# A change to a kernel

A Trainium2 kernel in raw Bass. Each change is traced through the code before it is run; then its result is given, and at the end why.

## The inputs

The reference program's inputs, by name, type and shape:

~~~text
L0_attn_x: float32 [2, 512, 512]
L0_attn_w_q: float32 [512, 512]
L0_attn_w_k: float32 [512, 512]
L0_attn_w_v: float32 [512, 512]
L0_attn_w_o: float32 [512, 512]
L0_ffn_gate_w: float32 [1376, 512]
L0_ffn_up_w: float32 [1376, 512]
L0_ffn_down_w: float32 [512, 1376]
L0_ffn_gate_scale: float32 []
L0_ffn_up_scale: float32 []
L0_ffn_down_scale: float32 []
L1_attn_in_proj_w: float32 [18560, 512]
L1_attn_conv_w: float32 [10240, 1, 4]
L1_attn_conv_b: float32 [10240]
L1_attn_dt_bias: float32 [128]
L1_attn_A_log: float32 [128]
L1_attn_D: float32 [128]
L1_attn_norm_w: float32 [8192]
L1_attn_out_w: float32 [512, 8192]
L1_ffn_lora_A: float32 [8, 16, 512]
L1_ffn_lora_B: float32 [8, 512, 16]
L1_ffn_W: float32 [512, 512]
L1_ffn_bias: float32 [512]
L1_ffn_lora_weights: float32 [8]
~~~

## The kernel

This version passes the check below. Parts that the changes do not touch are left out, as marked.

~~~python
from contextlib import ExitStack
import concourse.bass as bass
import numpy as np
from concourse import mybir
F32 = mybir.dt.float32
F32R = mybir.dt.float32r
ALU = mybir.AluOpType
ACT = mybir.ActivationFunctionType
AX = mybir.AxisListType
P = 128
B, L, D = 2, 512, 512
T = B * L
KT = D // P
NH, DK = 32, 16
HQ = 4
NQUAD = NH // HQ * B
# ... lines 17 to 23 left out
FF = 1376
FT = -(-FF // P)
# ... lines 26 to 30 left out
NTOK = T // CS
NC = L // CS
HU = 8
CU = HU * HP // P
# ... lines 35 to 37 left out
ENTRIES = ["B", "C", "g0", "x0", "x1", "g1", "x2", "x3", "g2", "turn B", "g3", "products",
# ... lines 39 to 55 left out
def after(eng, sem, value):
    if not isinstance(value, int) or value > 0:
        eng.wait_ge(sem, value)
class FeedMarks:
    def __init__(self, nc, ctx, name, raw_slots):
        self.arrived = [ctx.enter_context(nc.semaphore(f"{name}_arrived{s}")) for s in range(raw_slots)]
        self.hi_done = ctx.enter_context(nc.semaphore(f"{name}_hi_done"))
        self.lo_done = ctx.enter_context(nc.semaphore(f"{name}_lo_done"))
class Feed:
    def __init__(self, nc, ctx, name, slots, raw_slots, used, side="left", home=None, marks=None, halves=None):
        self.slots, self.raw_slots, self.used = slots, raw_slots, used
        self.begun = 0
        self.raw = home
        if home is None:
            self.raw = ctx.enter_context(nc.sbuf_tensor(f"{name}_raw", [P, raw_slots, 512], F32, side=side))
        if halves is None:
            halves = [ctx.enter_context(nc.sbuf_tensor(f"{name}_{n}", [P, slots, 512], F32R, side=side))
                      for n in ("hi", "lo")]
        self.hi, self.lo = halves
        marks = FeedMarks(nc, ctx, name, raw_slots) if marks is None else marks
        self.arrived, self.hi_done, self.lo_done = marks.arrived, marks.hi_done, marks.lo_done
# ... lines 77 to 110 left out
def product(pe, out, whi, wlo, xhi, xlo, start, stop):
    pe.matmul(out, wlo, xhi, start=start, stop=False)
# ... lines 113 to 120 stand in the diff
                  "shift_done normed turned hi_done lo_done").split())
        self.x_in = [sem(f"x_in{t}") for t in range(NTOK)]
        sb = lambda n, s: ctx.enter_context(nc.sbuf_tensor(f"ln0_{n}", s, F32))
        self.stats = sb("stats", [P, NTOK, 6])
        self.mv = sb("mean_var", [P, NTOK, 2])
        self.rs = sb("rstd", [P, NTOK])
        self.shift = sb("shift", [P, NTOK])
        self.c, self.x_load, self.x, self.xhi, self.xlo, self.slots = c, x_load, x, xhi, xlo, slots
# ... lines 129 to 142 left out
    def load(self, sp):
        for t in range(NTOK):
            sp.dma_start(self.x[:, t, :], self.x_load[self.tokens(t), :]).then_inc(self.x_in[t], 16)
    def load_vectors(self, sp):
        sp.dma_start(self.c.vec[:], self.c.vec_dram).then_inc(self.vec_in, 16)
# ... lines 148 to 165 left out
    def high(self, act, t):
        act.wait_ge(self.turned, t + 1)
        act.activation(self.xhi[:, :, self.tokens(t)], self.slot(t), ACT.Copy).then_inc(self.hi_done, 1)
    def scalar(self, act, feed):
        for t in range(NTOK + 3):
            if t >= 3:
                self.high(act, t - 3)
            if 1 <= t <= NTOK:
                self.normalise(act, t - 1)
            if t < NTOK:
                self.root(act, t)
            if 3 <= t < 3 + feed.begun:
                feed.split_hi(act, 0, t - 3, 0)
# ... lines 179 to 189 left out
    def low(self, dve, t):
        dve.wait_ge(self.hi_done, t + 1)
        dve.tensor_tensor(self.xlo[:, :, self.tokens(t)], self.slot(t),
                          self.xhi[:, :, self.tokens(t)].bitcast(F32), ALU.subtract).then_inc(self.lo_done, 1)
    def vector(self, dve):
        dve.memset(self.c.eps[:], LN_EPS).then_inc(self.eps_ready, 1)
        for t in range(NTOK + 3):
            if 1 <= t <= NTOK:
                self.scalars(dve, t - 1)
            if t < NTOK:
                self.moments(dve, t)
            if t >= 3:
                self.low(dve, t - 3)
def over_partitions(rows):
    return rows.rearrange("g t -> (g t)").rearrange("(p k) -> p k", p=P)
class Hidden:
    def __init__(self, nc, ctx, h, qs, ks):
        sem = lambda n: ctx.enter_context(nc.semaphore(f"hid_{n}"))
        self.hi_done, self.lo_done = sem("hi_done"), sem("lo_done")
        self.h = h
        part = lambda x: x[:].rearrange("p n j t -> p n (j t)")
        self.hi, self.lo = part(qs), part(ks)
    def high(self, act, k):
        act.activation(self.hi[:, k % 2, :], self.h[:, k, :], ACT.Copy).then_inc(self.hi_done, 1)
    def low(self, dve, k):
        dve.wait_ge(self.hi_done, k + 1)
# ... lines 216 to 223 stand in the diff
        self.stacked = [sem(f"stacked{i}") for i in range(NB)]
        self.qs, self.ks = qs, ks
        self.vs = sb("vs", [P, 2, NC, HQ, 32])
        self.v = sb("v", [P, NTOK, D])
        self.neg_hi, self.neg_lo = sem("neg_hi"), sem("neg_lo")
        self.max_in = [sem(f"max_in{i}") for i in range(NB)]
        self.nmh = sb("nmh", [HQ * 4, 2, P], F32R)
        self.nml = sb("nml", [HQ * 4, 2, P], F32R)
        self.mx = sb("mx", [P, 2, HQ * 4])
        self.nm = sb("nm", [P, 2, HQ * 4])
    def clear(self, pool):
        pool.memset(self.ks[:].bitcast(F32), 1.0).then_inc(self.cleared, 1)
# ... lines 236 to 247 left out
    def row_step(self, pe, rows, it, i, u, deep):
        n = it * NB + i
        if u == 0:
            pe.wait_ge(self.stacked[i], (it + 1) * 12 * 16)
        after(pe, self.max_done, n * 8 + (u - deep + 1))
        qt = u % 4
        for half in range(2):
            at = slice(half * HALF, half * HALF + KSTACK)
            mm = pe.matmul(rows[:, u % deep, half, :], self.qs[at, i, u // 4, qt * P:(qt + 1) * P],
                           self.ks[at, i, u // 4, :], start=True, stop=True)
        mm.then_inc(self.row_sum, 1)
# ... lines 259 to 284 left out
    def neg_max(self, sp, it, i):
        n = it * NB + i
        sp.wait_ge(self.neg_lo, n + 1)
        for r, src in ((0, self.nmh), (1, self.nml)):
            for half in range(2):
                at = half * HALF + KSTACK + r
                sp.dma_start(self.qs[at:at + 1, i, :, :].bitcast(F32)
                             .rearrange("o j (q t) -> o (j q) t", q=4),
                             src[half * 8:half * 8 + 8, i % 2, :].bitcast(F32)).then_inc(self.max_in[i], 16)
    def negate(self, dve, it, i):
        n = it * NB + i
        dve.wait_ge(self.max_done, n * 8 + 8)
# ... lines 297 to 305 stand in the diff
        qk_hi = ctx.enter_context(nc.sbuf_tensor("qk_hi", [P, NR, T], F32R))
# ... lines 307 to 327 stand in the diff
                    sp.dma_start(c.qk_dram[part, n % 2 * KT + n // 2], src[:, n % NR, :].bitcast(F32)
                                 ).then_inc(parts_out[n % NR], 16)
            norm.load(sp)
            feed.begin_load(sp)
            norm.load_vectors(sp)
            for n in range(3 * KT):
                if n >= feed.begun:
                    feed.load(sp, w, W_QKV + n, 0, n)
                if n >= S + 2:
                    parts(n - S - 2)
            for s in parts_out[0:2]:
                sp.wait_ge(s, 32)
            sp.wait_ge(st.cleared, 2)
            for i, n in enumerate(range(3 * KT - S - 2, nqk)):
                st.stack(sp, c, 0, i)
                parts(n)
# ... lines 344 to 354 stand in the diff
                    pe.wait_ge(feed.lo_done, n + 1)
                    if n >= 3:
                        pe.wait_ge(qk_l, n - 2)
                for k in ks:
                    mm = product(pe, ps[:, n % 3, b, :], feed.hi[:, s, k * P:(k + 1) * P],
                                 feed.lo[:, s, k * P:(k + 1) * P], xhi[:, k, b * L:(b + 1) * L],
                                 xlo[:, k, b * L:(b + 1) * L], k == 0, k == KT - 1)
                if b == B - 1:
                    mm.then_inc(tile_done, 1)
            for t in range(NTOK - 2):
                norm.turn(pe, t)
            pe.wait_ge(norm.lo_done, NC)
            half(0, 0, range(KT // 2))
            norm.turn(pe, NTOK - 2)
            half(0, 0, range(KT // 2, KT))
            norm.turn(pe, NTOK - 1)
            half(1, 0)
            pe.wait_ge(norm.lo_done, NTOK)
            half(0, 1)
            half(1, 1)
# ... lines 375 to 386 stand in the diff
                                 k == 0, k == KT - 1)
# ... lines 388 to 399 stand in the diff
                act.activation(qk_hi[:, n % NR, :], ps[:, n % 3, :, :].rearrange("p b t -> p (b t)"),
                               ACT.Copy, scale=scale[n]).then_inc(qk_h, 1)
            norm.scalar(act, feed)
            for n in range(3 * KT):
                if n >= feed.begun:
                    feed.split_hi(act, 0, n, n // feed.raw_slots)
                if n >= S:
                    hi(n - S)
            for t in range(NTOK):
                act.wait_ge(v_sum, t + 1)
                act.activation(v[:, t, :], pv[:, t % 2, :], ACT.Copy).then_inc(v_out, 1)
# ... lines 411 to 418 stand in the diff
                                         scale[n], qk_hi[:, n % NR, :].bitcast(F32),
                                         ALU.mult, ALU.subtract).then_inc(qk_l, 1)
            norm.vector(dve)
            dve.wait_ge(feed.lo_done, feed.begun)
            for n in range(3 * KT):
                if n >= feed.begun:
                    feed.split_lo(dve, 0, n)
                if n >= S:
                    lo(n - S)
            for i in range(2):
                for u in range(8):
                    st.maximum(dve, ps, 0, i, u, 2)
# ... lines 431 to 436 stand in the diff
        for k in (1, 0):
# ... lines 438 to 446 stand in the diff
        half_done, tanh_done, evac_done, scale_set = map(sem, "half_done tanh_done evac_done scale_set".split())
        key_sum, stacked, qs, ks, vs, v = st.key_sum, st.stacked, st.qs, st.ks, st.vs, st.v
        neg_hi, neg_lo, max_in = st.neg_hi, st.neg_lo, st.max_in
        sb = lambda n, s, d=F32: ctx.enter_context(nc.sbuf_tensor(f"att_{n}", s, d))
        pt = sb("pt", [P, 2, HQ, L])
        scales = sb("scales", [P, 3])
        rows = ctx.enter_context(nc.psum_tensor("att_rows", [P, 1, 2, L], F32))
        keys = ctx.enter_context(nc.psum_tensor("att_keys", [P, 2, L], F32))
# ... lines 455 to 461 stand in the diff
            return 2 * (FT - PER * (NIT - 1)) if last else 2 * PER
# ... lines 463 to 469 left out
        def sweep(eng, body):
            body(0, False)
            with eng.Fori(1, NIT - 1) as it:
                body(it, False)
# ... lines 474 to 481 stand in the diff
                src = v[:, i % 2 * NC:(i % 2 + 1) * NC, bass.ds(it * P + i // 2 * 64, 64)]
                pool.tensor_copy(vs[:, i % 2, :, :, 0:DK],
                                 src.rearrange("p t (h d) -> p t h d", h=HQ)).then_inc(v_staged, 1)
            def body(it, last):
                for i in range(NB):
                    stage(it, i)
                    for k in range(8):
# ... lines 489 to 497 stand in the diff
            def weights(it, i, last):
                for k in range(8):
                    for nn, half in ended(i * 8 + k, last):
                        if half == 0:
                            feed.load(sp, w, W_FFN + tile(it, nn + 5), it * (2 * PER), nn + 5)
            def body(it, last):
                for i in range(NB):
                    if not isinstance(it, int) or it > 0 or i > 0:
                        st.neg_max(sp, it, i)
                    if not (last and i >= 1):
                        st.stack(sp, c, *step(it, i, 3))
                    if i > 0:
                        out(it, i - 1)
                        weights(it, i - 1, last)
                    elif not isinstance(it, int) or it > 0:
                        out(it - 1, NB - 1)
                        weights(it - 1, NB - 1, False)
            for n in range(feed.begun, 5):
# ... lines 516 to 523 stand in the diff
                    pe.wait_ge(max_in[i], (it + 1) * 4 * 16)
                after(pe, exp_done, n * 16 + (u - 1))
                kt, j = u // HQ, PAIRED[u % HQ]
                at = slice(j // 2 * HALF, j // 2 * HALF + KSTACK + 2)
                pe.matmul(keys[:, u % 2, :], ks[at, i, j % 2, kt * P:(kt + 1) * P],
                          qs[at, i, j % 2, :], start=True, stop=True).then_inc(key_sum, 1)
            def pv(it, i, kt):
# ... lines 531 to 539 left out
            def gate_up(it, m):
# ... lines 541 to 550 left out
                if k == KT - 1 and p == 2:
                    mm.then_inc(half_done if b == 0 else tile_done, 1)
            def body(it, last):
                for i in range(NB):
                    for k in range(8):
# ... lines 556 to 559 left out
                        if k == 1 and not (last and i == NB - 1):
                            st.turn(pe, c, ptr, *step(it, i, 1))
                        if k == 0 and i > 0:
                            pv(it, i - 1, NC - 1)
                        elif k == 0 and (not isinstance(it, int) or it > 0):
                            pv(it - 1, NB - 1, NC - 1)
                        if k in (2, 4, 6):
# ... lines 567 to 576 stand in the diff
                if i >= 2:
                    dve.wait_ge(out_moved[i % 2], (it * 2 + 1) * 8 * 16)
                elif not isinstance(it, int) or it > 0:
                    dve.wait_ge(out_moved[i % 2], it * 2 * 8 * 16)
                dve.tensor_copy(oe[:, i % 2, :], pvs[:]).then_inc(out_copied, 1)
            def inner(it, nn, b):
                n = tile(it, nn)
                dst = h[:, bass.ds(it * PER + nn // 2, 1), b * L:(b + 1) * L].rearrange("p j t -> p (j t)")
                if nn % 2 == 0:
                    dve.wait_ge(tanh_done, it * (2 * PER) + (nn + b + 1))
                    dve.scalar_tensor_tensor(dst, dst, 1.0, gu[:, b, :], ALU.add, ALU.mult).then_inc(evac_done, 1)
                else:
                    dve.wait_ge(half_done if b == 0 else tile_done, n + 1)
                    dve.wait_ge(evac_done, n * 2 + (b - 1))
                    dve.scalar_tensor_tensor(dst, gu[:, b, :], scales[:, 1:2], dst, ALU.mult, ALU.mult
                                             ).then_inc(evac_done, 1)
            def body(it, last):
                for i in range(NB):
                    for k in range(8):
# ... lines 596 to 602 left out
                        if k == 3 and not (last and i == NB - 1):
                            st.low(dve, ptr, *step(it, i, 1))
                        if k == 7 and not (last and i >= NB - 2):
                            st.negate(dve, *step(it, i, 2))
                        for nn, b in ended(kk - 1, last) if kk else ():
                            inner(it, nn, b)
                        if last and i == NB - 1 and k in (4, 5):
# ... lines 610 to 615 stand in the diff
            dve.wait_ge(scale_set, 2)
            dve.tensor_tensor(scales[:, 1:2], scales[:, 0:1], scales[:, 2:3], ALU.mult).then_inc(scale_set, 1)
# ... lines 618 to 625 stand in the diff
                act.wait_ge(key_sum, n * 16 + (u + 1))
                after(act, pv_step, n * NC + (kt - 1))
                act.activation(pt[:, kt % 2, PAIRED[u % HQ], :], keys[:, u % 2, :], ACT.Exp).then_inc(exp_done, 1)
            def gate(it, nn, b):
                n = tile(it, nn)
                act.wait_ge(half_done if b == 0 else tile_done, n + 1)
                dst = h[:, bass.ds(it * PER + nn // 2, 1), b * L:(b + 1) * L].rearrange("p j t -> p (j t)")
                act.activation(dst, gu[:, b, :], ACT.Tanh, scale=scales[:, 0:1]).then_inc(tanh_done, 1)
            def events(it, kk, last):
                for nn, b in ended(kk, last):
                    if nn % 2 == 0:
# ... lines 637 to 642 stand in the diff
                    for u in range(16):
                        exps(it, i, u)
# ... lines 645 to 647 left out
                        if last and i == NB - 1 and u in (6, 8):
                            act.wait_ge(key_sum, NQUAD * 16 - 2 * 16)
                            hid.high(act, u // 2 - 3)
                        if u == 4 and not (last and i == NB - 1):
# ... lines 652 to 659 stand in the diff
         stats_done, var_done, std_done, rstd_done, scaled, turned, hi_done, lo_done, x_turned, x_copied) = map(
            sem, ("recip normed a_hi_done a_lo_done o_hi_done x_in summed added "
                  "stats_done var_done std_done rstd_done scaled turned hi_done lo_done x_turned x_copied").split())
        att_in = [sem(f"att_in{k}") for k in range(2)]
        x_out = [sem(f"x_out{k}") for k in range(2)]
        sb = lambda n, s, d=F32: ctx.enter_context(nc.sbuf_tensor(f"down_{n}", s, d))
        h_hi, h_lo = hid.hi, hid.lo
# ... lines 667 to 677 left out
        ps = ctx.enter_context(nc.psum_tensor("down_ps", [P, NTOK, D], F32))
        FIRST = 2 * FT
        OUT = FIRST + FT
# ... lines 681 to 687 stand in the diff
                for part in range(2):
                    sp.dma_start(parts(k)[:, part, :], c.att_dram[part, k * P:(k + 1) * P, :]
                                 ).then_inc(att_in[k % 2], 16)
# ... lines 691 to 701 stand in the diff
                    ssm_feed.begin_load(sp)
            sp.wait_ge(a_lo_done, KT)
            sp.wait_ge(h_lo_done, 4)
            sp.dma_start(x1, c.x_rows.rearrange("(n p) d -> p n d", p=P)).then_inc(x_in, 16)
            for t in range(NTOK):
                sp.wait_ge(x_copied, t + 1)
                sp.dma_start(c.x1_dram[:, :, tokens(t)], xt[:, t % 2, :, :]).then_inc(x_out[t % 2], 16)
        def tensor(pe, dt_tile, first_tile):
            for k in range(FT):
                n = FIRST + k
                pe.wait_ge(feed.lo_done, n + 1)
# ... lines 713 to 718 stand in the diff
            def turn_norm(t):
                pe.wait_ge(scaled, t + 1)
# ... lines 721 to 748 left out
        def scalar(act):
            def h_high(k):
                act.wait_ge(tile_done, FIRST + k - 1)
# ... lines 752 to 772 left out
            def high(t):
                act.wait_ge(turned, t + 1)
                act.activation(xhi[:, :, tokens(t)], turned_tile(t), ACT.Copy).then_inc(hi_done, 1)
# ... lines 776 to 788 left out
        def vector(dve):
# ... lines 790 to 813 left out
            def add(t):
# ... lines 815 to 817 left out
                dve.tensor_tensor(x1[:, t, :], x1[:, t, :], ps[:, t, :], ALU.add).then_inc(added, 1)
# ... lines 819 to 840 left out
        def gpsimd(pool):
            for n in range(FIRST + 2, OUT):
                feed.split_lo(pool, 0, n)
            for k in range(KT):
                n = OUT + k
                pool.wait_ge(o_hi_done, k + 1)
                pool.tensor_tensor(o_lo[:, k, :], feed.raw[:, n % feed.raw_slots, :], o_hi[:, k, :].bitcast(F32),
                                   ALU.subtract).then_inc(feed.lo_done, 1)
            dt_feed.begin_lo(pool)
            ssm_feed.begin_lo(pool)
        self.sync, self.tensor, self.scalar, self.vector, self.gpsimd = sync, tensor, scalar, vector, gpsimd
        self.first_tokens = lambda pe: pe.wait_ge(lo_done, NTOK // B)
        self.all_tokens = lambda pe: pe.wait_ge(lo_done, NTOK)
        self.bank_free = lambda pe, bank: pe.wait_ge(x_copied, bank + 1)
        def sums_written(eng):
# ... lines 856 to 862 stand in the diff
         seg_done, exp_done, cecl_done, st_done, y_done, states_done, decayed,
         state_done, t2_done, g_done, sq_done, sqa_done, sqs_done, cb_sum, cb_done,
         bt_turned, bt_done, c_copied, var_sum, var_done, var_out) = map(
            sem, (
# ... lines 867 to 870 left out
        dt_act, dt_dve, dt_turned, dt_copied, cum_out, par_out = map(
            sem, "dt_act dt_dve dt_turned dt_copied cum_out par_out".split())
        pre_done = sem("pre_done")
        rms_in, rms_sum, rms_std, rms_inv, rms_out = map(sem, "rms_in rms_sum rms_std rms_inv rms_out".split())
        cum_in = [sem(f"cum_in{i}") for i in range(2)]
# ... lines 876 to 881 stand in the diff
        gt = sb("gt", [P, 2, CU, T])
# ... lines 883 to 921 left out
        FIRST = ENTRIES.index("x4")
# ... lines 923 to 1010 left out
        o.tiles_done = lambda eng: eng.wait_ge(tile_done, after_tiles)
        o.unit0_gated = lambda eng: eng.wait_ge(g_done, G * NS - NTOK)
        o.unit0_summed = lambda eng: eng.wait_ge(t2_done, G * NS - NTOK)
        o.unit1_gated = lambda eng: eng.wait_ge(g_done, G * NS)
        o.unit1_summed = lambda eng, early=0: eng.wait_ge(t2_done, G * NS - early)
        o.scores_read = lambda eng: eng.wait_ge(y_done, G * NS)
        o.weights_split = lambda eng: eng.wait_ge(feed.lo_done, G * GT + NPRE + 1)
        o.base_copied = lambda eng: eng.wait_ge(pre_done, KT)
        o.squares_copied = lambda eng: eng.wait_ge(var_done, 2 * G)
        o.turn_read = lambda eng: eng.wait_ge(xp_done, G * NS)
        o.rstd_written = lambda eng: eng.wait_ge(rms_out, 16)
        o.squares_written = lambda eng: eng.wait_ge(var_out, 2 * G * B * 16)
        def groups_written(eng, groups):
            for q in g_out:
                eng.wait_ge(q, groups * (NS // 2) * 16)
        o.groups_written = groups_written
        out = Output(nc, ctx, c, w, marks, o, x_out)
        block = ctx.enter_context(nc.Block())
# ... lines 1029 to 1032 left out
        def _(sp):
# ... lines 1034 to 1037 left out
            def sums(g, s):
                arrays = 2 if s % NC > 0 else 1
                after(sp, seg_done, g * NS + (s - 1))
                after(sp, cecl_done, g * NCA + (carry(s - 1) if s > 0 else -1))
                src = c.cum_dram[s % NTOK, 0:arrays, bass.ds(g * (2 * HU) + s // NTOK * HU, HU), :]
                sp.dma_start(cumb[:, s % 2, 0:arrays, :, :], src.partition_broadcast(P)).then_inc(cum_in[s % 2], 16)
# ... lines 1044 to 1055 left out
            def squares_out(g, unit):
                sp.wait_ge(var_done, g * 2 + (unit + 1))
# ... lines 1058 to 1063 stand in the diff
                    weight((0, e))
                if e == 8:
                    down.sums_written(sp)
# ... lines 1067 to 1084 left out
            def body(g, last):
                for s in range(NS):
# ... lines 1087 to 1101 left out
                    if last and s == 8:
                        sp.wait_ge(var_out, 2 * (G - 1) * B * 16)
# ... lines 1104 to 1121 left out
        def _(pe):
# ... lines 1123 to 1135 left out
            def entry(g, e, batches=range(B)):
# ... lines 1137 to 1139 left out
                if is_tile(e):
# ... lines 1141 to 1148 left out
                    if batches[-1] == B - 1:
                        mm.then_inc(tile_done, 1)
# ... lines 1151 to 1213 left out
            def dt_product(pe, b):
                down.bank_free(pe, B + b)
                if b == 0:
                    pe.wait_ge(dt_feed.lo_done, 1)
                    down.first_tokens(pe)
                for k in range(KT):
                    mm = product(pe, pp[:, 1, b, :], dt_feed.hi[:, 0, k * P:(k + 1) * P],
                                 dt_feed.lo[:, 0, k * P:(k + 1) * P], xhi[:, k, b * L:(b + 1) * L],
                                 xlo[:, k, b * L:(b + 1) * L], k == 0, k == KT - 1)
                if b == B - 1:
                    mm.then_inc(dt_tile, 1)
# ... lines 1225 to 1230 stand in the diff
            first_tile(pe, 1)
            for e in range(1, FIRST):
# ... lines 1233 to 1269 left out
        def _(act):
# ... lines 1271 to 1273 left out
            def first_tap(g, e):
                g, e = place(g, e)
                act.wait_ge(tile_done, g * GT + (rank(e, is_tile) + 1))
# ... lines 1277 to 1284 left out
            def copy_pre(i):
                act.wait_ge(tile_done, G * GT + (i + 1))
# ... lines 1287 to 1294 left out
            def silu(g, e):
# ... lines 1296 to 1300 left out
                else:
                    act.wait_ge(tile_done, g * GT + (rank(e, is_tile) + 1))
# ... lines 1303 to 1330 left out
            def copy_squares(k, unit):
                act.wait_ge(var_sum, k + 1)
                act.activation(sqs[0:32 * B, unit, 0:L], p_state[0:32 * B, :], ACT.Copy).then_inc(var_done, 1)
            def lora_high():
                act.wait_ge(dt_dve, 6 + NTOK)
                act.wait_ge(tile_done, G * GT + LORA + 1)
# ... lines 1337 to 1342 stand in the diff
            act.activation(e_, z, ACT.Abs).then_inc(dt_act, 1)
            act.wait_ge(dt_act, 2)
# ... lines 1345 to 1412 left out
        def _(dve):
# ... lines 1414 to 1489 left out
            def lora_low():
                for b in range(B):
# ... lines 1492 to 1497 stand in the diff
            for e in range(FIRST):
                if e == DT_SUM:
# ... lines 1500 to 1510 left out
                    dve.tensor_scalar(lc[:], c.vec[:, V_LORA:V_LORA + 1], 2.0, None, ALU.mult).then_inc(dt_dve, 1)
# ... lines 1512 to 1554 left out
        def _(pool):
# ... lines 1556 to 1593 left out
                pool.tensor_tensor(sqs[:, s // NTOK, t * CS:(t + 1) * CS], sq[:, 0, :], sq[:, 1, :], ALU.add
                                   ).then_inc(sqs_done, 1)
# ... lines 1596 to 1601 stand in the diff
            for r in range(feed.begun, rank(FIRST, is_tile) + AHEAD):
                low((0, r))
# ... lines 1604 to 1627 left out
class OutMarks:
    def __init__(self, nc, ctx):
        sem = lambda n: ctx.enter_context(nc.semaphore(f"out_{n}"))
        (self.tile_done, self.sq_in, self.eps_set, self.std, self.rstd, self.rstd_out, self.rstd_in, self.x_in,
         self.scaled, self.g_hi_done, self.g_lo_done, self.added, self.stored, self.sq_sum,
         self.base_added, self.rest_in, self.sums_done, self.lora_hi, self.lora_lo) = several = [sem(n) for n in (
            "tile_done sq_in eps_set std rstd rstd_out rstd_in x_in scaled g_hi_done g_lo_done added stored "
            "sq_sum base_added rest_in sums_done lora_hi lora_lo").split()]
        self.g_in = [sem(f"g_in{i}") for i in range(4)]
        self.feed = FeedMarks(nc, ctx, "out", 4)
        self.cleared = [*several, *self.g_in, *self.feed.arrived, self.feed.hi_done, self.feed.lo_done]
class OutHomes:
    pass
class Output:
    NR, NQ, NB = 4, 2, 2 * CU
    def __init__(self, nc, ctx, c, w, m, homes, x_out):
        self.c, self.w, self.m, self.o, self.x_out = c, w, m, homes, x_out
        self.feed = Feed(nc, ctx, "out", 4, 4, m.tile_done, home=homes.raw, marks=m.feed, halves=(homes.hi, homes.lo))
        sb = lambda n, s: ctx.enter_context(nc.sbuf_tensor(f"out_{n}", s, F32))
        self.sums = sb("sums", [P, T // P])
        self.halves = sb("halves", [P, 2, T // P])
        self.eps = sb("eps", [P, 1])
    def load_w(self, sp, n):
        self.feed.load(sp, self.w, W_OUT + NPRE + 1 + n, 0, n)
    def load_g(self, sp, n):
        after(sp, self.m.scaled, n - self.NR + 1)
        sp.dma_start(self.o.graw[n % self.NR], self.c.g_dram[n]).then_inc(self.m.g_in[n % self.NR], 16)
# ... lines 1655 to 1666 left out
    def sync(self, sp, squares_out):
# ... lines 1668 to 1671 left out
        for n in range(G * NB):
# ... lines 1673 to 1688 left out
            if n == NB:
                sp.wait_ge(m.rstd, 1)
                sp.dma_start(over_partitions(c.rs_dram[G - 1:G]), self.sums[:]).then_inc(m.rstd_out, 16)
# ... lines 1692 to 1697 left out
        for k, _, cols in o.pairs:
            done += 1
            sp.wait_ge(m.added, done)
            sp.dma_start(self.x_out[k * P:(k + 1) * P, cols], o.x[:, k, cols]).then_inc(m.stored, 16)
        sp.wait_ge(m.stored, done * 16)
    def tensor(self, pe, last_squares):
        m, o, NB, NQ, feed = self.m, self.o, self.NB, self.NQ, self.feed
# ... lines 1705 to 1715 left out
        pe.wait_ge(m.lora_lo, B)
# ... lines 1717 to 1725 left out
        for n in range(G * NB):
            pe.wait_ge(m.g_lo_done, n + 1)
            pe.wait_ge(feed.lo_done, n + 1)
            if n == 0:
# ... lines 1730 to 1735 left out
                gated(n, SQ).then_inc(m.tile_done, 1)
            elif n < G * NB - 1:
                for bank in (0, 2, 4, 6, 1, 3, 5, 7):
                    mm = gated(n, bank)
                mm.then_inc(m.tile_done, 1)
# ... lines 1741 to 1756 left out
    def scalar(self, act, last_square, copy_squares):
        m, NB = self.m, self.NB
        self.g_high(act, 0)
        last_square()
        for n in range(G * NB):
            if n > 0:
                self.high(act, n)
            if n == 4:
                act.wait_ge(m.eps_set, 1)
                act.wait_ge(m.sq_sum, 1)
                act.activation(self.sums[:], self.sums[:], ACT.Sqrt, scale=1.0 / GS, bias=self.eps[:, 0:1]
                               ).then_inc(m.std, 1)
            if n + 1 < G * NB:
                self.g_high(act, n + 1)
            if n == 0:
                copy_squares()
    def vector(self, dve):
        c, m, o, NB, NR, NQ = self.c, self.m, self.o, self.NB, self.NR, self.NQ
        def low(n):
            self.feed.split_lo(dve, 0, n, c.vec[:, V_NW + n:V_NW + n + 1])
        def scale_g(n):
            dve.wait_ge(m.g_in[n % NR], (n // NR + 1) * 16)
            after(dve, m.g_lo_done, n - NQ + 1)
            dve.tensor_tensor(o.gs[:, n % NQ, :], o.graw[n % NR], o.rs[n // NB], ALU.mult).then_inc(m.scaled, 1)
# ... lines 1781 to 1789 left out
        for n in range(G * NB):
# ... lines 1791 to 1794 left out
            if n == 5:
                dve.wait_ge(m.std, 1)
                dve.reciprocal(self.sums[:], self.sums[:]).then_inc(m.rstd, 1)
# ... lines 1798 to 1815 left out
        for n, (k, bank, cols) in enumerate(o.pairs):
            dve.wait_ge(m.sums_done, n + 1)
            dve.scalar_tensor_tensor(o.x[:, k, cols], bank, c.vec[:, V_OB + k:V_OB + k + 1], o.x[:, k, cols],
# ... lines 1819 to 1825 stand in the diff
    c.qk_dram = scratch("qk_parts", (2, 2 * KT, P, T))
    c.qk_rows = c.qk_dram.rearrange("a (s n) p t -> a s (n p) t", s=2)
# ... lines 1828 to 1835 left out
    with ExitStack() as ctx:
        sb = lambda cx, n, s, d=F32, side="left": cx.enter_context(nc.sbuf_tensor(n, s, d, side=side))
        c.ident, c.ones = sb(ctx, "ident", [P, P]), sb(ctx, "ones", [P, P])
        c.causal = sb(ctx, "causal", [P, P])
# ... lines 1840 to 1846 stand in the diff
            with ExitStack() as cx:
                ffn_done = sem(cs, "ffn_tile_done")
                ffn_feed = Feed(nc, cx, "ffn", 3, 3, ffn_done, marks=FeedMarks(nc, cs, "ffn", 3))
                ffn_feed.begin(2, w, W_FFN)
                att_moved = [sem(cs, f"att_moved{i}") for i in range(2)]
# ... lines 1852 to 1873 stand in the diff
        m = m.reshape(-1, P, KT, P)
# ... lines 1875 to 1877 left out
    def padded(m):
        return np.concatenate([m, np.zeros((FT * P - FF, m.shape[1]), m.dtype)])
    gate, up = cols(padded(a["L0_ffn_gate_w"])), cols(padded(a["L0_ffn_up_w"]))
    down = rows(padded(np.ascontiguousarray(a["L0_ffn_down_w"].T)))
# ... lines 1882 to 1900 left out
    vec = np.concatenate([
# ... lines 1902 to 1919 left out
~~~

## The check

Each version is built for the chip and then run in the instruction-level simulator with its race detector on. The run must end, and the outputs must be finite and agree with the reference within bounds. A version can fail by a data race, a semaphore race, a deadlock, NaN or inf, wrong values, a read of memory that it has not written, or a refusal by the build. The simulator fills memory that was never written with NaN and refuses most reads of bytes that still belong to an earlier tile.

## Change 1, to the kernel above

~~~diff
--- before.py
+++ after.py
@@ -113,8 +113,8 @@
     pe.matmul(out, whi, xlo, start=False, stop=False)
     return pe.matmul(out, whi, xhi, start=False, stop=stop)
 class FirstNorm:
-    def __init__(self, nc, ctx, c, x_load, x, xhi, xlo, slots):
-        sem = lambda n: ctx.enter_context(nc.semaphore(f"ln0_{n}"))
+    def __init__(self, nc, semaphores, ctx, c, x_load, x, xhi, xlo, slots):
+        sem = lambda n: semaphores.enter_context(nc.semaphore(f"ln0_{n}"))
         (self.const_ready, self.vec_in, self.eps_ready, self.stats_done, self.var_done, self.std_done, self.rstd_done,
          self.shift_done, self.normed, self.turned, self.hi_done, self.lo_done) = map(
             sem, ("const_ready vec_in eps_ready stats_done var_done std_done rstd_done "
@@ -216,8 +216,8 @@
         dve.tensor_tensor(self.lo[:, k % 2, :], self.h[:, k, :], self.hi[:, k % 2, :].bitcast(F32), ALU.subtract
                           ).then_inc(self.lo_done, 1)
 class Stacks:
-    def __init__(self, nc, ctx, qs, ks):
-        sem = lambda n: ctx.enter_context(nc.semaphore(f"stk_{n}"))
+    def __init__(self, nc, semaphores, ctx, qs, ks):
+        sem = lambda n: semaphores.enter_context(nc.semaphore(f"stk_{n}"))
         sb = lambda n, s, d=F32: ctx.enter_context(nc.sbuf_tensor(f"stk_{n}", s, d))
         self.cleared, self.key_sum = sem("cleared"), sem("key_sum")
         self.row_sum, self.max_done, self.neg_done, self.neg_t = map(sem, "row_sum max_done neg_done neg_t".split())
@@ -297,9 +297,9 @@
         after(dve, self.neg_t, n - 1)
         dve.tensor_scalar(self.nm[:, i % 2, :], self.mx[:, i % 2, :], -1.0, None, ALU.mult
                           ).then_inc(self.neg_done, 1)
-def emit_qkv(nc, c, w, x_load, xhi, xlo, st, feed, tile_done, next_feed):
-    with ExitStack() as ctx:
-        sem = lambda n: ctx.enter_context(nc.semaphore(f"qkv_{n}"))
+class Projections:
+    def __init__(self, nc, semaphores, ctx, c, w, x_load, xhi, xlo, st, feed, tile_done, next_feed):
+        sem = lambda n: semaphores.enter_context(nc.semaphore(f"qkv_{n}"))
         qk_h, qk_l, v_sum, v_out = map(sem, "qk_h qk_l v_sum v_out".split())
         NR = 3
         parts_out = [sem(f"parts_out{i}") for i in range(NR)]
@@ -307,21 +307,18 @@
         qk_lo = ctx.enter_context(nc.sbuf_tensor("qk_lo", [P, NR, T], F32R))
         ps = ctx.enter_context(nc.psum_tensor("qkv_ps", [P, 3, B, L], F32))
         pv = ctx.enter_context(nc.psum_tensor("qkv_pv", [P, 2, 512], F32))
-        norm = FirstNorm(nc, ctx, c, x_load, st.v, xhi, xlo, (pv[:, 0, :], pv[:, 1, :], ps[:, 2, 0, :], ps[:, 2, 1, :]))
-        block = ctx.enter_context(nc.Block())
+        norm = FirstNorm(nc, semaphores, ctx, c, x_load, st.v, xhi, xlo, (pv[:, 0, :], pv[:, 1, :], ps[:, 2, 0, :], ps[:, 2, 1, :]))
         nqk = 2 * KT
         scale = [DK ** -0.5, 1.0] * KT
         v, S = st.v, feed.slots
         ptr = ps[:, 2, 0, :]
         HELD = NTOK // 2
-        @block.gpsimd
-        def _(pool):
+        def gpsimd(pool):
             norm.constants(pool)
             feed.begin_lo(pool)
             st.clear(pool)
             next_feed.begin_lo(pool)
-        @block.sync
-        def _(sp):
+        def sync(sp):
             def parts(n):
                 sp.wait_ge(qk_l, n + 1)
                 for part, src in enumerate((qk_hi, qk_lo)):
@@ -344,11 +341,7 @@
             next_feed.begin_load(sp)
             st.stack(sp, c, 0, NB - 2)
             st.neg_max(sp, 0, 0)
-            sp.wait_ge(norm.vec_in, 16)
-            for i, s in enumerate(parts_out):
-                sp.wait_ge(s, len(range(i, nqk, NR)) * 32)
-        @block.tensor
-        def _(pe):
+        def tensor(pe):
             def half(n, b, ks=range(KT)):
                 s = n % S
                 if b == 0 and ks[0] == 0:
@@ -375,12 +368,17 @@
             for n in range(2, nqk):
                 for b in range(B):
                     half(n, b)
+            def maxima(t):
+                for u in (2 * t, 2 * t + 1):
+                    st.row_step(pe, ps, 0, u // 8, u % 8, 2)
             for t in range(NTOK):
                 if t >= 2:
                     pe.wait_ge(v_out, t - 1)
                 for k in range(KT):
                     if t == 0:
                         pe.wait_ge(feed.lo_done, nqk + k + 1)
+                    if t > 0 and k == 1:
+                        maxima(t)
                     s = (nqk + k) % S
                     mm = product(pe, pv[:, t % 2, :], xhi[:, k, t * P:(t + 1) * P],
                                  xlo[:, k, t * P:(t + 1) * P], feed.hi[:, s, :], feed.lo[:, s, :],
@@ -388,12 +386,10 @@
                 mm.then_inc(v_sum, 1)
                 if t == 0:
                     pe.wait_ge(qk_l, nqk)
-                for u in (2 * t, 2 * t + 1):
-                    st.row_step(pe, ps, 0, u // 8, u % 8, 2)
+                    maxima(t)
                 if t == HELD:
                     st.turn(pe, c, ptr, 0, 0)
-        @block.scalar
-        def _(act):
+        def scalar(act):
             def hi(n):
                 act.wait_ge(tile_done, n + 1)
                 after(act, parts_out[n % NR], n // NR * 32)
@@ -411,8 +407,7 @@
                 if t == HELD:
                     st.high(act, ptr, 0, 0)
                     next_feed.begin_hi(act)
-        @block.vector
-        def _(dve):
+        def vector(dve):
             def lo(n):
                 dve.wait_ge(qk_h, n + 1)
                 dve.scalar_tensor_tensor(qk_lo[:, n % NR, :], ps[:, n % 3, :, :].rearrange("p b t -> p (b t)"),
@@ -431,6 +426,14 @@
                     if (i, u) == (1, 1):
                         st.low(dve, ptr, 0, 0)
                 st.negate(dve, 0, i)
+        self.sync, self.tensor, self.scalar, self.vector, self.gpsimd = sync, tensor, scalar, vector, gpsimd
+        def parts_written(eng):
+            for i, s in enumerate(parts_out):
+                eng.wait_ge(s, len(range(i, nqk, NR)) * 32)
+        self.parts_written = parts_written
+        self.vectors_in = lambda eng: eng.wait_ge(norm.vec_in, 16)
+        self.values_summed = lambda eng: eng.wait_ge(v_sum, NTOK)
+        self.values_out = lambda eng: eng.wait_ge(v_out, NTOK)
 def move_sums(sp, c, oe, out_moved, it, i):
     r = it * P + i // 2 * 64
     for j in range(HQ):
@@ -438,9 +441,9 @@
             sp.dma_start(c.att_dram[k, bass.ds(r + j * DK, DK), i % 2 * L:(i % 2 + 1) * L],
                          oe[32 * j + DK * k:32 * j + DK * (k + 1), i % 2, :]
                          ).then_inc(out_moved[i % 2], 16)
-def emit_attention(nc, c, w, xhi, xlo, st, hid, feed, tile_done, out_moved, oe):
-    with ExitStack() as ctx:
-        sem = lambda n: ctx.enter_context(nc.semaphore(f"att_{n}"))
+class Attention:
+    def __init__(self, nc, semaphores, ctx, c, w, xhi, xlo, st, hid, feed, tile_done, out_moved, oe, projections):
+        sem = lambda n: semaphores.enter_context(nc.semaphore(f"att_{n}"))
         exp_done, pv_step, out_copied, v_staged = map(
             sem, "exp_done pv_step out_copied v_staged".split())
         h = hid.h
@@ -455,7 +458,6 @@
         pvs = ctx.enter_context(nc.psum_tensor("att_pv", [P, L], F32))
         ptr = ctx.enter_context(nc.psum_tensor("att_tr", [P, 512], F32))
         gu = ctx.enter_context(nc.psum_tensor("att_gu", [P, B, L], F32))
-        block = ctx.enter_context(nc.Block())
         STEPS = NB * 8
         MM = 3 * KT * B
         def tiles(last):
@@ -474,8 +476,7 @@
             body(NIT - 1, True)
         def step(it, i, d):
             return it + (i + d) // NB, (i + d) % NB
-        @block.gpsimd
-        def _(pool):
+        def gpsimd(pool):
             def stage(it, i):
                 n = it * NB + i
                 after(pool, pv_step, (n - 1) * NC)
@@ -489,9 +490,9 @@
                         for nn, half in ended(i * 8 + k, last):
                             if half == 0:
                                 feed.split_lo(pool, it * (2 * PER), nn + 2)
+            projections.values_out(pool)
             sweep(pool, body)
-        @block.sync
-        def _(sp):
+        def sync(sp):
             def out(it, i):
                 sp.wait_ge(out_copied, it * NB + i + 1)
                 move_sums(sp, c, oe, out_moved, it, i)
@@ -516,8 +517,7 @@
                 feed.load(sp, w, W_FFN + n, 0, n)
             sweep(sp, body)
             weights(NIT - 1, NB - 1, True)
-        @block.tensor
-        def _(pe):
+        def tensor(pe):
             def key_step(it, i, u):
                 n = it * NB + i
                 if u == 0:
@@ -567,10 +567,10 @@
                             pv(it, i, k // 2 - 1)
                         for m in products(i * 8 + k, last):
                             gate_up(it, m)
+            projections.values_out(pe)
             sweep(pe, body)
             pv(NIT - 1, NB - 1, NC - 1)
-        @block.vector
-        def _(dve):
+        def vector(dve):
             def out(it, i):
                 n = it * NB + i
                 dve.wait_ge(pv_step, n * NC + NC)
@@ -610,6 +610,9 @@
                             hid.low(dve, k - 4)
                 for nn, b in ended(STEPS - 1, last):
                     inner(it, nn, b)
+            projections.vectors_in(dve)
+            projections.values_summed(dve)
+            projections.parts_written(dve)
             sc = lambda k: c.vec[:, V_SC + k:V_SC + k + 1]
             dve.tensor_scalar(scales[:, 0:1], sc(0), 0.5, None, ALU.mult).then_inc(scale_set, 1)
             dve.tensor_tensor(scales[:, 2:3], sc(1), sc(2), ALU.mult).then_inc(scale_set, 1)
@@ -618,8 +621,7 @@
             dve.wait_ge(scale_set, 3)
             sweep(dve, body)
             out(NIT - 1, NB - 1)
-        @block.scalar
-        def _(act):
+        def scalar(act):
             def exps(it, i, u):
                 n = it * NB + i
                 kt = u // HQ
@@ -637,6 +639,7 @@
                         gate(it, nn, b)
                     if b == 0:
                         feed.split_hi(act, it * (2 * PER), nn + 2, it * (2 * PER // feed.raw_slots) + (nn + 2) // feed.raw_slots)
+            projections.parts_written(act)
             act.wait_ge(scale_set, 3)
             def body(it, last):
                 for i in range(NB):
@@ -652,8 +655,11 @@
                             st.high(act, ptr, *step(it, i, 1))
                 events(it, STEPS - 1, last)
             sweep(act, body)
+        self.sync, self.tensor, self.scalar, self.vector, self.gpsimd = sync, tensor, scalar, vector, gpsimd
+        self.last_sums_copied = lambda eng: eng.wait_ge(out_copied, NQUAD)
+        self.last_tile_read = lambda eng: eng.wait_ge(evac_done, 2 * FT * B)
 class Down:
-    def __init__(self, nc, semaphores, ctx, c, w, xhi, xlo, hid, feed, tile_done, att_moved, oe, dt_feed, ssm_feed):
+    def __init__(self, nc, semaphores, ctx, c, w, xhi, xlo, hid, feed, tile_done, att_moved, oe, dt_feed, ssm_feed, attention):
         sem = lambda n: semaphores.enter_context(nc.semaphore(f"down_{n}"))
         h, h_hi_done, h_lo_done = hid.h, hid.hi_done, hid.lo_done
         (recip, normed, a_hi_done, a_lo_done, o_hi_done, x_in, summed, added,
@@ -681,7 +687,7 @@
         tokens = lambda t: slice(t * CS, (t + 1) * CS)
         turned_tile = lambda t: ps[:, t, :].rearrange("p (k n) -> p k n", k=KT)
         def sync(sp):
-            def attention(k):
+            def sums(k):
                 if k == 1:
                     sp.wait_ge(h_lo_done, 2)
                 after(sp, a_lo_done, k - 1)
@@ -691,11 +697,11 @@
             move_sums(sp, c, oe, att_moved, NIT - 1, NB - 1)
             for s in att_moved:
                 sp.wait_ge(s, NQUAD // 2 * 2 * HQ * 16)
-            attention(0)
+            sums(0)
             for n in range(FIRST + 5, OUT + KT):
                 feed.load(sp, w, W_FFN + n, 0, n)
                 if n in (FIRST + 5, FIRST + 7, FIRST + 9):
-                    attention((n - FIRST - 3) // 2)
+                    sums((n - FIRST - 3) // 2)
                 if n == FIRST + 11:
                     sp.wait_ge(h_lo_done, 7)
                     dt_feed.begin_load(sp)
@@ -713,6 +719,10 @@
                 pe.wait_ge(h_lo_done, k + 1)
                 q = n % feed.slots
                 for t in range(NTOK):
+                    if k == 0 and t == 4:
+                        attention.last_sums_copied(pe)
+                    if k == 0 and t == 6:
+                        attention.last_tile_read(pe)
                     mm = product(pe, ps[:, t, :], h_hi[:, k % 2, tokens(t)], h_lo[:, k % 2, tokens(t)],
                                  feed.hi[:, q, :], feed.lo[:, q, :], k == 0, False)
                 mm.then_inc(tile_done, 1)
@@ -856,7 +866,7 @@
             for q in x_out:
                 eng.wait_ge(q, NTOK // 2 * 16)
         self.sums_written = sums_written
-def emit_ssm(nc, c, w, xhi, xlo, feed, tile_done, dt_feed, dt_tile, semaphores, down, x_out):
+def emit_ssm(nc, c, w, xhi, xlo, feed, tile_done, dt_feed, dt_tile, semaphores, retired, stages, down, x_out):
     with ExitStack() as ctx:
         sem = lambda n: semaphores.enter_context(nc.semaphore(f"ssm_{n}"))
         (tap_done, taps, conv_done, x_done, gate_done, turned, xp_done, xw_done,
@@ -876,6 +886,7 @@
         g_out = [sem(f"g_out{i}") for i in range(2)]
         gpar_in = [sem(f"gpar_in{i}") for i in range(2)]
         dec_in = [sem(f"dec_in{i}") for i in range(2)]
+        retired.close()
         marks = OutMarks(nc, semaphores)
         sb = lambda n, s: ctx.enter_context(nc.sbuf_tensor(f"ssm_{n}", s, F32))
         xc = sb("xc", [P, 2, CU, T])
@@ -1058,6 +1069,8 @@
                 for b in range(B):
                     sp.dma_start(c.var_dram[unit, bass.ds(g, 1), b * L:(b + 1) * L],
                                  sqs[32 * b:32 * b + 1, unit, 0:L]).then_inc(var_out, 16)
+            for stage in stages:
+                stage.sync(sp)
             down.sync(sp)
             for e in range(rank(FIRST, is_tile) + AHEAD + 2):
                 if e >= feed.begun:
@@ -1225,6 +1238,8 @@
             def first_tile(pe, b):
                 down.bank_free(pe, b)
                 entry(0, 0, range(b, b + 1))
+            for stage in stages:
+                stage.tensor(pe)
             down.tensor(pe, dt_product, first_tile)
             down.all_tokens(pe)
             dt_product(pe, 1)
@@ -1337,6 +1352,8 @@
                 for b in range(B):
                     act.activation(h_hi[b], pp[:, (NE + LORA) % 2, b, :], ACT.Copy, scale=lc[:, 0:1]
                                    ).then_inc(marks.lora_hi, 1)
+            for stage in stages:
+                stage.scalar(act)
             down.scalar(act)
             act.activation(na[:], c.vec[:, V_ALOG:V_ALOG + 1], ACT.Exp).then_inc(dt_act, 1)
             act.wait_ge(dt_dve, 1)
@@ -1492,6 +1509,8 @@
                     dve.wait_ge(marks.lora_hi, b + 1)
                     dve.scalar_tensor_tensor(h_lo[b], pp[:, (NE + LORA) % 2, b, :], lc[:, 0:1], h_hi[b].bitcast(F32),
                                              ALU.mult, ALU.subtract).then_inc(marks.lora_lo, 1)
+            for stage in stages:
+                stage.vector(dve)
             down.vector(dve)
             dve.wait_ge(dt_tile, 1)
             dve.tensor_scalar(z, slot(1), c.vec[:, V_DTB:V_DTB + 1], None, ALU.add).then_inc(dt_dve, 1)
@@ -1596,6 +1615,8 @@
             def low(r):
                 gg, rr = r
                 feed.split_lo(pool, gg * GT, rr)
+            for stage in stages:
+                stage.gpsimd(pool)
             down.gpsimd(pool)
             for s in marks.cleared:
                 pool.sem_clear(s)
@@ -1819,7 +1840,7 @@
                                      ALU.add, ALU.add).then_inc(m.added, 1)
 class Constants:
     pass
-def build(nc, w, vec, x_rows, x_out, upto=99):
+def build(nc, w, vec, x_rows, x_out):
     c = Constants()
     c.vec_dram, c.x_rows = vec, x_rows
     scratch = lambda n, s: nc.dram_tensor(n, s, F32).ap()
@@ -1840,7 +1861,7 @@
         c.eps, c.vec = sb(ctx, "eps", [P, 1]), sb(ctx, "vectors", [P, NV])
         xhi, xlo = sb(ctx, "xhi", [P, KT, T], F32R), sb(ctx, "xlo", [P, KT, T], F32R)
         sem = lambda cx, n: cx.enter_context(nc.semaphore(n))
-        with ExitStack() as cs:
+        with ExitStack() as cs, ExitStack() as retired:
             ssm_done, dt_done = sem(cs, "ssm_tile_done"), sem(cs, "dt_tile_done")
             ssm_feed = Feed(nc, cs, "ssm", 3, 3, ssm_done)
             dt_feed = Feed(nc, cs, "dtw", 1, 1, dt_done, home=())
@@ -1852,22 +1873,23 @@
                 qs = sb(cx, "stk_qs", [P, NB, HQ // 2, L], F32R)
                 ks = sb(cx, "stk_ks", [P, NB, HQ // 2, L], F32R)
                 with ExitStack() as cy:
-                    st = Stacks(nc, cy, qs, ks)
+                    st = Stacks(nc, cs, cy, qs, ks)
                     with ExitStack() as cz:
-                        qkv_done = sem(cz, "qkv_tile_done")
-                        qkv_feed = Feed(nc, cz, "qkv", 4, 4, qkv_done)
+                        qkv_done = sem(retired, "qkv_tile_done")
+                        qkv_feed = Feed(nc, cz, "qkv", 4, 4, qkv_done, marks=FeedMarks(nc, retired, "qkv", 4))
                         qkv_feed.begin(3, w, W_QKV)
-                        emit_qkv(nc, c, w, x_rows, xhi, xlo, st, qkv_feed, qkv_done, ffn_feed)
+                        projections = Projections(nc, retired, cz, c, w, x_rows, xhi, xlo, st, qkv_feed, qkv_done, ffn_feed)
                     h = sb(cx, "ffn_h", [P, FT, T], F32, "right")
                     hid = Hidden(nc, cs, h, qs, ks)
                     oe = ssm_feed.raw[:, 0:2, :]
-                    emit_attention(nc, c, w, xhi, xlo, st, hid, ffn_feed, ffn_done, att_moved, oe)
-                if upto <= 1: return
+                    attention = Attention(nc, cs, cy, c, w, xhi, xlo, st, hid, ffn_feed, ffn_done, att_moved, oe,
+                                          projections)
                 dt_feed.raw = h[:, 6:7, 0:512]
                 ssm_feed.begin(3, w, W_SSM)
                 dt_feed.begin(1, w, W_DT)
-                down = Down(nc, cs, cx, c, w, xhi, xlo, hid, ffn_feed, ffn_done, att_moved, oe, dt_feed, ssm_feed)
-            emit_ssm(nc, c, w, xhi, xlo, ssm_feed, ssm_done, dt_feed, dt_done, cs, down, x_out)
+                down = Down(nc, cs, cx, c, w, xhi, xlo, hid, ffn_feed, ffn_done, att_moved, oe, dt_feed, ssm_feed,
+                            attention)
+            emit_ssm(nc, c, w, xhi, xlo, ssm_feed, ssm_done, dt_feed, dt_done, cs, retired, (projections, attention), down, x_out)
 def layout(i):
     a = {k: np.ascontiguousarray(v) for k, v in i.items()}
     def cols(m):
~~~

### Trace

1. The hunks in order:
- `FirstNorm` and `Stacks` take their semaphores from a longer-lived stack.
- `emit_qkv` becomes `Projections`. It has no Block, and SP's final waits on `vec_in` and `parts_out` go.
- `maxima(t)` moves the two row steps of t > 0 to before `k == 1` of the value product.
- Helper waits are added: `parts_written`, `vectors_in`, `values_summed`, `values_out`.
- `emit_attention` becomes `Attention`, without a Block. `values_out` is added on pool and pe, three waits on dve, and `parts_written` on act.
- `Down` gains `last_sums_copied` before t == 4 and `last_tile_read` before t == 6, and renames `attention(k)` to `sums(k)`.
- `emit_ssm` calls `retired.close()` before `OutMarks`, and runs both stages ahead of `down` on all five engines.
- `build` drops `upto` and passes the stacks and objects.

2. Does the moved `maxima` break a group or deadlock? At t = 0 the steps u = 0, 1 follow the product, after `pe.wait_ge(qk_l, nqk)`. For t = 1..7 they sit inside the group of `pv[:, t % 2, :]`. `qkv_ps` is 6 banks and `qkv_pv` 2; row steps write banks 0-3, the group banks 6-7. A start in another bank clears nothing of it (the Trainium skill on PSUM: a zero region is one bank by the quadrants written). At t = 4, steps 8 and 9 wait for `max_done` 7 and 8 (n = 1: 8 + 0 for u = 0, with deep = 2 giving 7). At t = 7, step 15 waits for 14. DVE stops at `st.low` after maximum (1, 1), needing the turn at HELD = 4. That turn needs only n = 0's negation, whose rows came at t = 0..3. Steps 10 and 11 need 9 and 10, given before that stop. No cycle.

3. SP lost `parts_out`. Does a stack read unwritten `qk_dram`? In iteration 0 the 128 rows are q tile 0 and k tile 0, n = 0 and 1, covered by `for s in parts_out[0:2]: sp.wait_ge(s, 32)`. `st.stack(0, 3)` stays in those. Stack (1, 0) is issued at i = 1, after `st.neg_max(sp, 0, 1)`, which waits for `neg_lo` 2. DVE's `st.low` for n = 1 stands in the attention sweep, behind `projections.parts_written(dve)`. The three targets over nqk = 8 are 3, 3, 2 tiles, times 32: 96, 96, 64, all of them. The order reaches SP through DVE, and the stack is safe.

4. Staging of values. `values_out(pool)` waits for `v_out` 8 before `pool.tensor_copy(vs...)` reads `v`. ACT writes all eight tiles, so the reader is ordered. PE's same wait covers the reads of `pv`, banks 6 and 7, which become `att_gu`. Closed.

5. SBUF reuse after `cz`. The left stack held `qkv_raw` 8 KiB, hi 8, lo 8, then `qk_hi`, `qk_lo` and the norm arrays. `pt` is 2 * 4 * 512 * 4 = 16 KiB and `scales` follows. ACT writes `pt` after `key_sum`; that PE work is behind every qkv matmul, and the Trainium skill on the tensor engine says matmuls complete in program order. DVE writes `scales` after `v_sum` 8, behind the last reads of the weight halves. `h` may meet `qk_hi`/`qk_lo`: ACT and DVE both wait for the DMAs that read them. `c.vec` is read by DVE after `vec_in` 16; ACT starts after `scale_set` 3.

6. PSUM between projections and attention. Allocation order gives rows banks 0-1, keys 2-3, `att_pv` 4, `att_tr` 5, gu 6-7. Row step 15 used slot 1, banks 2-3, and DVE's maximum of it reads there. Key step 0 writes bank 2. Is it behind `max_done` 16? `key_step` waits only for `max_in[0]` 64 and, at u = 0, for no exponent. `neg_lo` 1 comes after maximum (1, 1), so `max_in[0]` proves `max_done` 10. `v_out` 8 comes from ACT and does not prove DVE's `max_done` 16. The first attention row step, n = 2, u = 0, deep = 1, waits for `max_done` 16. Put before key step 0, it closes this; put after, bank 2 has an unordered write and read. That order stands in lines 556 to 559, left out. The question stays open there.

7. The other banks at this boundary: rows bank 0-1 wait for 16. Bank 4 was `ptr`; its readers high and low (0, 0) precede `neg_lo` 1, hence `max_in[0]`. Bank 5 was read by `lo`, before PE passed `qk_l` 8. Fine.

8. Attention to down. `down_ps[:, t]` is bank t. Banks 0-1: the last maxima precede `max_in[3]`, waited for by the last quad's key step. Banks 2-3: the final `pv` needs the last exponents. Bank 4: `last_sums_copied` waits for `out_copied` NQUAD = 16, after DVE's last copy. Bank 5: the last turn's readers also precede `max_in`. Banks 6-7: `last_tile_read` waits for `evac_done` 2 * 11 * 2 = 44, one per tile and batch; even tiles' DVE work waits for `tanh_done`, so ACT's reads are inside it.

9. SBUF at that boundary. The first `sums(0)` DMA comes after all `att_moved`, hence after the last copy from `att_pv`, after all PE reads of `pt`, `v` and `vs`. The last `inner` reads of `scales` come earlier on DVE, a strict FIFO. `h_high(2)` waits for `tile_done` FIRST + 1, after the evacuation wait at k = 0. `h` chunks are complete by then.

10. Semaphore reuse. `OutMarks` makes 19 + 4 + 4 + 2 = 29. The retired stack holds 12 + 8 for the norm, 4 + 3 for the projections, 1 tile semaphore and 6 feed marks: 34. Their last uses: `parts_out` by DVE and ACT, `v_out` by PE and pool, `v_sum` by DVE and ACT, `vec_in` by DVE. Pool clears after `o_hi_done` 4. ACT's work there depends on `att_in` from SP and on PE's `tile_done` through `h_high`, and on DVE's evacuation through PE. Every engine has left the retired waits by then. The `Stacks` and `Attention` semaphores live in `cs`, so they are not reused.

11. Closures and names. The bodies are emitted later, but `feed.begun` of qkv is 3 and of ffn 2 by then, and only `dt_feed.raw` is rebound. The name clash is avoided by `sums(k)`. PSUM tensors are still freed by `cz` and `cy` before the next owner, 8 banks each time.

12. The added waits form no cycle: SP needs neither DVE's nor ACT's attention work to finish `parts`, and PE reaches `v_sum` 8 with DVE still in its maxima loop.

13. Weighing: the riskiest new access is key step 0 on bank 2 against the maximum of row step 15. Its closing wait would be the row step's `after(pe, self.max_done, ...)` of 16, if it stands first in the omitted lines. All printed boundaries carry deliberate and sufficient waits, and no printed line shows a failure. The forecast is a pass, with a PSUM data race as the main alternative.

Verdict before the run: it passes the check (chance of passing: 70 in 100).

### Result

The version failed with a data race.

~~~text
RaceCondition: Single-core race (core 0)
WRITE(down_ratio) without proper synchronization with prior op WRITE(att_pt) which is Activation instruction #369, but this WRITE is only synchronized with Activation instructions through #364. The current op is SDMA packets on HWDGE queue of SP (qSPDynamicHW) engines 0,1,2,3,4,5,6,7,8,9,10,11,12,13,14,15 (#448 on engine 0).
Prior Instruction I-15020 : ACT Activation wait:S[att_pv_step]>=62 out=[dt.float32@att_pt_set+2048:[[4096, 128], [1, 512]]] in=[dt.float32@att_keys_set:[[1024, 128], [1, 512]], 0, 1, 0] func=ActivationFunctionType.Exp  update:S[att_exp_done]++1
Current Instruction I-859 :  SP DMACopy wait:S[att_moved1]>=1024 out=[dt.float32@down_ratio_set:[[2048, 128], [1, 1024]]] in=[dt.float32@att_sums_set:[[1024, 128], [1, 1024]]] queue=qSPDynamicHW mode=Copy oob_is_err=True cce_op=AluOpType.bypass single_packet=False ant_dge_precooked=True  update:S[down_att_in0]+=16
~~~

## Trying a fix

The message pairs an ACT `Exp` write of `att_pt` (Activation #369) with SP's load of `down_ratio`; SP is ordered only after #364. The `Exp` waits for `att_pv_step` 62 = 15 * 4 + 2, so n = 15, kt = 3, and element 2048 is slot 1 of `pt`. `Down.sync` starts with the last quad's `move_sums` without waiting for `out_copied`; removing the Block from `emit_attention` took away the order. The transfers can read stale `oe` and still bring `att_moved1` to 1024, so step 9's "hence" is false. A repair must hold `move_sums` until `out_copied` is 16: DVE's copy follows `pv_step` 64 and the last exponents. Waiting only before `sums(0)` would leave `oe` read too early. PE's `last_sums_copied` does not hold SP.

~~~diff
--- before.py
+++ after.py
@@ -695,4 +695,5 @@
                     sp.dma_start(parts(k)[:, part, :], c.att_dram[part, k * P:(k + 1) * P, :]
                                  ).then_inc(att_in[k % 2], 16)
+            attention.last_sums_copied(sp)
             move_sums(sp, c, oe, att_moved, NIT - 1, NB - 1)
             for s in att_moved:
~~~

The new wait puts both the read of `oe` and, through `att_moved`, the write of `down_ratio` behind DVE's sixteenth copy, hence behind the last exponents. No cycle appears: that copy needs `out_moved[1]` at 896, already issued, and SP has issued the attention sweep's weight loads before `down.sync`. No space or semaphore is added. The remaining risk is a later access in left-out lines of `down` that also relied on the removed barrier. Chance of passing: 84 in 100.

The patched version passed the check.

The run confirms that one wait on SP removes the reported race and that nothing it hid fails the check; the patched version was not run on a chip. The patch cures the fault and keeps the change whole: only SP's too-early start on the last sums is given up. That `pv_step` 64 follows the last exponents rests on the body of `pv`, left-out lines 531 to 539; the patched run, which no longer reports the pair, bears it out.

## Why change 1 failed

The rule, from the code and the message: a DMA's completion proves nothing about a compute instruction that was not ordered before its issue, directly or through a chain of waits. Before the change, the attention's own Block stood between DVE's last copy and `Down.sync`. A chip can be harmed: the Trainium skill's architecture page says that engines synchronize only through semaphores, and the moved bytes may be stale sums (values not run).

The trace in hindsight. Step 9's sentence on the first `sums(0)` DMA assumed that the last move follows the last copy. Setting the bare `move_sums` call beside `out`, which waits for `out_copied` first, would have shown the gap: `move_sums` itself holds only `dma_start` calls. So would step 1's list: the attention's Block disappears, and `last_sums_copied` is given to `pe` alone.

Step 8 used that wait for bank 4 and did not ask whether SP needed it too. Step 13's "deliberate and sufficient waits" was false for the same reason, and so was its "no printed line shows a failure": the bare call is printed. The danger left open in step 6, key step 0 against the maximum of row step 15, is not what was reported. The patched version has the same lines there and passes the check, so that alternative is no fault that the checker finds.

To carry over. When a Block between two stages is removed, check on each engine the later stage's accesses to memory that the earlier stage used, those that finish its work included, and find for each that conflicts with an earlier access what orders the two, such as a wait, a chain of waits or an explicit drain that leads back to the earlier access, or, between two matmuls on one row tile, program order. About compute instructions, a DMA's completion count carries only the order that stood before the DMA was issued.
